# A change to a kernel

A Trainium2 kernel in raw Bass. Each change is traced through the code before it is run; then its result is given, and at the end why.

## The inputs

From the reference program:

~~~python
kernel_name = 'mk_decoder_postln_d2_seqx_r8_d1acb9'
~~~

The reference program's inputs, by name, type and shape:

~~~text
x: float32 [16, 128, 256]
ctx_2048: float32 [16, 128, 256]
L0_attn_W_in: float32 [256, 1156]
L0_attn_conv_w: float32 [640, 4]
L0_attn_conv_b: float32 [640]
L0_attn_dt_bias: float32 [4]
L0_attn_A_log: float32 [4]
L0_attn_D: float32 [4]
L0_attn_norm_w: float32 [512]
L0_attn_W_out: float32 [512, 256]
L0_xattn_Wq: float32 [512, 256]
L0_xattn_Wk: float32 [256, 64]
L0_xattn_Wv: float32 [256, 64]
L0_xattn_Wsk: float32 [256, 64]
L0_xattn_Wsv: float32 [256, 64]
L0_xattn_Wo: float32 [256, 256]
L0_ffn_weight: float8_e4m3fn [256, 256]
L0_ffn_weight_scale: float32 []
L0_ffn_input_scale: bfloat16 []
L1_attn_W_Q: float32 [16, 128, 256]
L1_attn_W_K: float32 [16, 128, 256]
L1_attn_W_V: float32 [16, 128, 256]
L1_attn_W_O: float32 [16, 256, 128]
L1_xattn_time_decay: float32 [256]
L1_xattn_time_first: float32 [256]
L1_ffn_w1: float32 [1024, 256]
L1_ffn_g1: float32 [256]
L1_ffn_w2: float32 [1024, 256]
L1_ffn_g2: float32 [256]
L1_ffn_w3: float32 [256, 1024]
L1_ffn_g3: float32 [1024]
~~~

## The kernel

This version passes the check below. Parts that the changes do not touch are left out, as marked.

~~~python
from contextlib import ExitStack
import concourse.bass as bass
from concourse import mybir
F32 = mybir.dt.float32
BF16 = mybir.dt.bfloat16
I32 = mybir.dt.int32
U8 = mybir.dt.uint8
FP8 = mybir.dt.float8e4
ACT = mybir.ActivationFunctionType
ALU = mybir.AluOpType
AX_X = mybir.AxisListType.X
B, T, D = 16, 128, 256
KD = D // 128
DI, DS, NH = 512, 64, 4
NCH = (DI + 2 * DS) // 128
ZX = 2 * DI + 2 * DS + NH
XH, XG, XD = 32, 8, 8
XR = XH // XG
AH, AE = 16, 128
FF = 1024
KF = FF // 128
MASKED = -1e30
ROUND = 1.5 * 2.0 ** 23
ATANH_HALF = 0.5493061443340549
LN_EPS, SSM_EPS, RMS_EPS = 1e-5, 1e-5, 1e-8
class Step:
    def __init__(self, t, parity, peeled):
        self.t, self.parity, self.peeled = t, parity, peeled
    def due(self, lag):
        if self.peeled:
            return [(self.t - lag, (self.t - lag) % 2)] if 0 <= self.t - lag < B else []
        return [(self.t - lag, (self.parity - lag) % 2)]
def pipeline(eng, step, depth):
    head = depth + 2 + depth % 2
    for t in range(head):
        step(Step(t, t % 2, True))
    with eng.Fori(head // 2, B // 2) as pair:
        t = pair * 2
        step(Step(t, 0, False))
        step(Step(t + 1, 1, False))
    for t in range(B, B + depth):
        step(Step(t, t % 2, True))
def need(eng, sem, value):
    if isinstance(value, int) and value <= 0:
        return
    eng.wait_ge(sem, value)
def decoder(nc, a):
    idle = {}
    def settle(eng):
        if eng.engine not in idle:
            idle[eng.engine] = nc.alloc_semaphore(f"idle_{len(idle)}")
        eng.sem_inc(idle[eng.engine], 1)
    ctx = ExitStack()
    with ctx:
        def sb(name, shape, dt=F32):
            return ctx.enter_context(nc.sbuf_tensor(name, shape, dt))
        def sem(name):
            return ctx.enter_context(nc.semaphore(name))
        bank = [ctx.enter_context(nc.psum_tensor(f"bank{n}", [128, 512], F32)) for n in range(8)]
        x_res = sb("x_res", [128, B, D])
        ident = sb("ident", [128, 128])
        identb = sb("identb", [128, 128], BF16)
        le = sb("le", [128, 128])
        gt = sb("gt", [128, 128])
        ones = sb("ones", [128, 128])
        mask_q = sb("mask_q", [128, 2, 2 * T], BF16)
# ... lines 67 to 72 stand in the diff
        k_tok = sb("k_tok", [128, 2, XG, 2, 64], BF16)
        v_init = sb("v_init", [128, 2, 2, XG, 32])
        w_in = sb("w_in", [128, KD, ZX])
        w_out = sb("w_out", [128, DI // 128, D])
        conv_w = sb("conv_w", [128, NCH, 4])
        conv_b = sb("conv_b", [128, NCH])
        norm_w = sb("norm_w", [128, DI // 128])
        dt_bias = sb("dt_bias", [1, NH])
        neg_a = sb("neg_a", [128, NH])
        d_row = sb("d_row", [128, NH])
        wq_x = sb("wq_x", [128, 2 * KD, D])
        wkv_x = sb("wkv_x", [128, 2, KD, 128])
        wo_x = sb("wo_x", [128, KD, D])
        w8 = sb("w8", [128, KD, D], FP8)
        w8b = sb("w8b", [128, KD, D], BF16)
        s_w = sb("s_w", [128, 1])
        s_xb = sb("s_xb", [128, 1], BF16)
        s_x = sb("s_x", [128, 3])
        wkvd = sb("wkvd", [128, KD, 2])
        dec = sb("dec", [128, KD])
        eu = sb("eu", [128, KD])
        g12 = sb("g12", [128, 2, D])
        g3 = sb("g3", [128, FF])
        wt1 = sb("wt1", [128, KD, FF], BF16)
        wt2 = sb("wt2", [128, KD, FF], BF16)
        wt3 = sb("wt3", [128, KF, D], BF16)
        tern = sb("tern", [128, 3, 8])
        cf = sb("cf", [128, 3])
        big = sb("big", [128, 4 * AH * AE * KD])
        wqk_a = big[:, 0:2 * KD * AH * AE].rearrange("p (w k n) -> p w k n", w=2, k=KD)
        wv_a = big[:, 2 * KD * AH * AE:3 * KD * AH * AE].rearrange("p (k n) -> p k n", k=KD)
        wo_a = big[:, 3 * KD * AH * AE:].rearrange("p (h n) -> p h n", h=AH)
        raw = [big[:, n * 2048:(n + 1) * 2048] for n in range(3)]
        tmp_lt = big[:, 3 * 2048:4 * 2048]
        w8t = tmp_lt[:, 0:KD * D]
        w8m = tmp_lt[:, KD * D:KD * D + KD * D // 4].bitcast(U8)
        work = sb("work", [128, 13312])
        room = [0]
        def take(shape, dt=F32):
            n = 1
            for s in shape:
                n *= s
            words = n if dt != BF16 else n // 2
            v = work[:, room[0]:room[0] + words]
            room[0] += words
            assert room[0] <= 13312, room[0]
            if dt != F32:
                v = v.bitcast(dt)
            if len(shape) == 1:
                return v
            names = "abcdef"[:len(shape)]
            return v.rearrange(f"p ({' '.join(names)}) -> p {' '.join(names)}", **dict(zip(names, shape)))
        res = sb("res", [128, 2, D])
        stats = sb("stats", [128, 2, 6])
        mv = sb("mv", [128, 2, 2])
        rstd = sb("rstd", [128, 2, 2])
        s_const = sem("s_const")
        s_ready = sem("s_ready")
# ... lines 131 to 139 left out
        def ln_stats(dve, ph, i, p):
# ... lines 141 to 144 left out
            settle(dve)
            nc.vector.bn_aggr(mv[:, p, :], stats[:, p, :]).then_inc(ln_sum[ph], 1)
        def ln_power(pool, ph, i, p):
            need(pool, ln_sum[ph], 3 * i + 3)
            need(pool, ln_done[ph], i - 1)
            settle(pool)
            nc.gpsimd.tensor_scalar(rstd[:, p, 0:1], mv[:, p, 1:2], LN_EPS, 1.0, ALU.add, ALU.mult)\
# ... lines 152 to 155 left out
        def ln_apply(dve, ph, i, p):
            need(dve, ln_rstd[ph], 2 * i + 2)
            nc.vector.tensor_scalar(x_res[:, i, :] if isinstance(i, int) else x_res[:, bass.ds(i, 1), :],
                                    res[:, p, :] if isinstance(i, int) else res[:, p:p + 1, :],
                                    mv[:, p, 0:1], rstd[:, p, 1:2],
                                    ALU.subtract, ALU.mult).then_inc(ln_done[ph], 1)
# ... lines 162 to 202 left out
        def mamba_sync(sp):
# ... lines 204 to 208 left out
            pipeline(sp, step, 0)
        def mamba_tensor(pe):
# ... lines 211 to 261 left out
            pipeline(pe, step, 2)
        def mamba_scalar(act):
            def step(st):
                for i, p in st.due(0):
# ... lines 266 to 273 left out
                    nc.scalar.activation(dts[:, p, 2, :], dts[:, p, 0, :], ACT.Exp, scale=-1.0).then_inc(m_ev, 1)
# ... lines 275 to 277 left out
                    nc.scalar.activation(ez[:, p, :], bank[1][:, :], ACT.Exp, scale=-1.0).then_inc(m_ev, 1)
                    need(act, m_ev, 8 * i + 5)
                    nc.scalar.activation(dts[:, p, 3, :], dts[:, p, 2, :], ACT.Ln, bias=1.0).then_inc(m_ev, 1)
                for i, p in st.due(1):
                    need(act, m_c, 3 * i + 1)
                    need(act, m_mix, 4 * i)
                    nc.scalar.activation(decay.rearrange("p a b -> p (a b)"), bank[5][:, :], ACT.Exp).then_inc(m_dec, 1)
                for i, p in st.due(0):
                    need(act, m_conv, 20 * i + 20)
                    need(act, m_silu, 4 * i - 4)
                    nc.scalar.activation(ev[:, p, :, :], cv[:, p, :, :], ACT.Exp, scale=-1.0).then_inc(m_exp, 1)
                for i, p in st.due(1):
# ... lines 290 to 292 left out
                    nc.scalar.activation(sq, yg[:, p, :], ACT.Square, accum_out=ms[:, p, 0:1]).then_inc(m_sq, 1)
# ... lines 294 to 296 left out
            pipeline(act, step, 1)
        def mamba_gpsimd(pool):
            def step(st):
                for i, p in st.due(0):
                    need(pool, m_ev, 8 * i + 8)
                    need(pool, m_mix, 4 * i - 4)
                    settle(pool)
                    nc.gpsimd.tensor_tensor(dts[:, p, 4, :], dts[:, p, 1, :], dts[:, p, 3, :], ALU.add).then_inc(m_dt, 1)
# ... lines 305 to 310 left out
                    nc.gpsimd.tensor_scalar(ez[:, p, :], ez[:, p, :], 1.0, 1.0, ALU.add, ALU.mult).then_inc(m_one, 1)
                    need(pool, m_exp, i + 1)
                    settle(pool)
                    nc.gpsimd.tensor_scalar(ev[:, p, :, :], ev[:, p, :, :], 1.0, 1.0, ALU.add, ALU.mult).then_inc(m_onec, 1)
                for i, p in st.due(1):
                    need(pool, m_sq, i + 1)
                    need(pool, ln_sum["mamba"], 3 * i - 5)
                    settle(pool)
                    nc.gpsimd.tensor_scalar(ms[:, p, 1:2], ms[:, p, 0:1], 1.0 / DI, SSM_EPS, ALU.mult, ALU.add).then_inc(m_rs, 1)
# ... lines 320 to 323 left out
            pipeline(pool, step, 2)
        def mamba_vector(dve):
            def step(st):
                for i, p in st.due(0):
                    need(dve, m_ev, 8 * i + 2)
                    need(dve, m_exp, i - 1)
                    for k in range(4):
                        for c in range(NCH):
                            x_k = pad[:, p, c, 1 + k:1 + k + T]
                            if k == 0:
                                nc.vector.tensor_scalar(cv[:, p, c, :], x_k, conv_w[:, c, 0:1], conv_b[:, c:c + 1],
                                                        ALU.mult, ALU.add).then_inc(m_conv, 1)
                            else:
                                need(dve, m_conv, 20 * i + NCH * (k - 1) + c + 1)
                                nc.vector.scalar_tensor_tensor(cv[:, p, c, :], x_k, conv_w[:, c, k:k + 1], cv[:, p, c, :],
                                                               ALU.mult, ALU.add).then_inc(m_conv, 1)
                    need(dve, m_one, i + 1)
                    nc.vector.reciprocal(ez[:, p, :], ez[:, p, :]).then_inc(m_gate, 1)
# ... lines 342 to 356 left out
                for i, p in st.due(2):
# ... lines 358 to 360 left out
                    nc.vector.scalar_tensor_tensor(res[:, p:p + 1, :], bank[6][:, 256:512].unsqueeze(1), ms[:, p, 2:3], row(x_res, i),
                                                   ALU.mult, ALU.add).then_inc(ln_sum["mamba"], 1)
                    ln_stats(dve, "mamba", i, p)
                for i, p in st.due(1):
# ... lines 365 to 368 left out
                    nc.vector.tensor_tensor(yg[:, p, :], bank[7][:, :], xd_m, ALU.add).then_inc(m_yg, 1)
# ... lines 370 to 372 left out
                for i, p in st.due(0):
                    need(dve, m_onec, i + 1)
                    nc.vector.reciprocal(ev[:, p, :, :], ev[:, p, :, :]).then_inc(m_silu, 1)
# ... lines 376 to 382 left out
            pipeline(dve, step, 2)
# ... lines 384 to 430 left out
        def cross_sync(sp):
# ... lines 432 to 437 left out
            pipeline(sp, step, 0)
        def cross_tensor(pe):
# ... lines 440 to 542 left out
            pipeline(pe, step, 3)
        def cross_scalar(act):
            act.wait_ge(ln_done["mamba"], B)
            def step(st):
# ... lines 547 to 569 left out
                for i, p in st.due(0):
                    need(act, c_pj, i + 1)
                    need(act, c_sp, 10 * i)
                    nc.scalar.activation(q_f, bank[3][:, 0:D], ACT.Copy, scale=float(XD) ** -0.5).then_inc(c_pe, 1)
                    nc.scalar.copy(k_f, bank[3][:, D:D + 128].rearrange("p (s g d) -> p s g d", s=2, g=XG)).then_inc(c_pe, 1)
                for i, p in st.due(2):
                    for s in range(2):
                        need(act, c_pv, 2 * i - 1 + s)
                        for c in range(2):
                            need(act, c_st, 4 * i + 2 * s + c + 1)
                            for j in range(XR):
                                nc.scalar.activation(pT[s][:, c, :, j, :], bank[4 + j][:, :].rearrange("p (g t) -> p g t", g=4), ACT.Exp)\
                                    .then_inc(c_ex, 1)
            pipeline(act, step, 3)
        def cross_gpsimd(pool):
            pool.wait_ge(ln_done["mamba"], B)
            def step(st):
                for i, p in st.due(0):
                    need(pool, c_xt, i - 1)
                    need(pool, ln_done["mamba"], i + 1)
                    settle(pool)
# ... lines 591 to 595 left out
                    settle(pool)
# ... lines 597 to 599 left out
                    settle(pool)
                    nc.gpsimd.tensor_tensor(q_rh, q_h, q_tok[:, p, :, 0:XD], ALU.subtract).then_inc(c_sp, 1)
                    need(pool, c_sp, 10 * i + 2)
                    settle(pool)
# ... lines 604 to 606 left out
                    settle(pool)
                    nc.gpsimd.tensor_tensor(q_tok[:, p, :, 5 * XD:6 * XD], q_rh, q_tok[:, p, :, 3 * XD:4 * XD], ALU.subtract).then_inc(c_sp, 1)
# ... lines 609 to 614 left out
                    settle(pool)
# ... lines 616 to 619 left out
                    settle(pool)
                    nc.gpsimd.tensor_tensor(k_rh, k_h, k_t[:, :, 0:XD], ALU.subtract).then_inc(c_sp, 1)
                    need(pool, c_sp, 10 * i + 7)
                    settle(pool)
# ... lines 624 to 626 left out
                    settle(pool)
                    nc.gpsimd.tensor_tensor(k_t[:, :, 2 * XD:3 * XD], k_rh, k_t[:, :, XD:2 * XD], ALU.subtract).then_inc(c_sp, 1)
                    need(pool, c_sp, 10 * i + 9)
                    settle(pool)
# ... lines 631 to 633 left out
            pipeline(pool, step, 3)
        def cross_vector(dve):
            dve.wait_ge(ln_done["mamba"], B)
            def step(st):
                for i, p in st.due(3):
                    need(dve, c_nt, i)
                    for s in range(2):
                        o = bank[6 + s][:, :].rearrange("p (j g d) -> p j g d", j=XR, d=32)
                        need(dve, c_ot, 2 * i + s + 1)
                        nc.vector.reciprocal(rc[:, s, :, :].unsqueeze(3), o[:, :, :, XD:XD + 1]).then_inc(c_on, 1)
# ... lines 644 to 652 left out
                for i, p in st.due(3):
                    need(dve, c_wo, i + 1)
                    need(dve, ln_done["cross"], i - 1)
                    nc.vector.tensor_tensor(res[:, p:p + 1, :], bank[5][:, 0:D].unsqueeze(1), row(x_res, i), ALU.add)\
                        .then_inc(ln_sum["cross"], 1)
                    ln_stats(dve, "cross", i, p)
                for i, p in st.due(1):
                    for n in range(4):
                        need(dve, c_s, 4 * i + n + 1)
                        for j in range(XR):
                            nc.vector.tensor_reduce(mx[:, p, 2 * n:2 * n + 2, j], bank[j][:, :].rearrange("p (g k) -> p g k", g=2),
                                                    AX_X, ALU.max).then_inc(c_mx, 1)
# ... lines 665 to 668 left out
                    nc.vector.tensor_tensor(own[:, 0, :], neg_pos[:, :], mx_h, ALU.subtract).then_inc(c_qmm, 1)
                    nc.vector.tensor_tensor(part[0], neg_pos[:, :], mx_h, ALU.subtract).then_inc(c_qmm, 1)
                    need(dve, c_qmm, 5 * i + 2)
                    nc.vector.tensor_tensor(own[:, 1, :], own[:, 0, :], part[0], ALU.subtract).then_inc(c_qmm, 1)
                    nc.vector.tensor_tensor(part[1], own[:, 0, :], part[0], ALU.subtract).then_inc(c_qmm, 1)
                    need(dve, c_qmm, 5 * i + 4)
                    nc.vector.tensor_tensor(part[2], own[:, 1, :], part[1], ALU.subtract).then_inc(c_qmm, 1)
# ... lines 676 to 684 left out
            pipeline(dve, step, 3)
# ... lines 686 to 695 left out
        def fp8_tensor(pe):
# ... lines 697 to 711 left out
            pipeline(pe, step, 2)
        def fp8_scalar(act):
# ... lines 714 to 720 left out
            pipeline(act, step, 0)
        def fp8_gpsimd(pool):
# ... lines 723 to 726 left out
            pipeline(pool, step, 0)
        def fp8_vector(dve):
            dve.wait_ge(ln_done["cross"], B)
            def step(st):
                for i, p in st.due(2):
                    need(dve, f_o, i + 1)
                    need(dve, ln_done["fp8"], i - 1)
                    nc.vector.scalar_tensor_tensor(res[:, p:p + 1, :], bank[1][:, 0:D].unsqueeze(1), s_x[:, 2:3], row(x_res, i),
                                                   ALU.mult, ALU.add).then_inc(ln_sum["fp8"], 1)
                    ln_stats(dve, "fp8", i, p)
                for i, p in st.due(0):
# ... lines 738 to 748 left out
                    nc.vector.tensor_tensor(f_s[:, p, :], f_c[:, p, :], f_e[:, p, :], ALU.add).then_inc(f_quant, 1)
                    need(dve, f_quant, 6 * i + 5)
                    nc.vector.tensor_tensor(f_q[:, p, :], f_s[:, p, :], f_e[:, p, :], ALU.subtract).then_inc(f_quant, 1)
                for i, p in st.due(2):
                    ln_apply(dve, "fp8", i, p)
            pipeline(dve, step, 2)
# ... lines 755 to 785 left out
        def causal_tensor(pe):
# ... lines 787 to 847 left out
            pipeline(pe, step, 1)
        def causal_scalar(act):
            act.wait_ge(ln_done["fp8"], B)
            def step(st):
# ... lines 852 to 856 left out
                for n in range(GR + 2):
                    for i, p in attn if n < GR else []:
                        need(act, a_mx, 4 * i + n + 1)
                        need(act, a_t, 4 * i + n - 1)
                        for j in range(4):
                            nc.scalar.activation(a_p[:, n % 2, j, :], bank[0][:, j * T:(j + 1) * T], ACT.Exp,
                                                 bias=a_m[:, n % 2, j:j + 1], accum_out=a_sum[:, n % 2, j:j + 1]).then_inc(a_ex, 1)
                    for i, p in proj if n < GR else []:
                        need(act, a_qk, 4 * i + n + 1)
                        need(act, a_s, 4 * i - 4 + n + 1)
                        nc.scalar.activation(a_q[:, 4 * n:4 * n + 4, :].rearrange("p a b -> p (a b)"), bank[1][:, :], ACT.Copy,
                                             scale=float(AE) ** -0.5).then_inc(a_qe, 1)
# ... lines 869 to 877 left out
            pipeline(act, step, 1)
        def causal_gpsimd(pool):
            pool.wait_ge(ln_done["fp8"], B)
            def step(st):
                for i, p in st.due(0):
                    need(pool, a_xt, i - 1)
                    settle(pool)
# ... lines 885 to 892 left out
            pipeline(pool, step, 2)
        def causal_vector(dve):
            dve.wait_ge(ln_done["fp8"], B)
            def step(st):
                proj, attn = st.due(0), st.due(1)
                for i, p in st.due(2):
                    need(dve, a_o, i + 1)
                    need(dve, ln_done["causal"], i - 1)
                    nc.vector.tensor_tensor(res[:, p:p + 1, :], bank[6][:, 0:D].unsqueeze(1), row(x_res, i), ALU.add)\
                        .then_inc(ln_sum["causal"], 1)
                    ln_stats(dve, "causal", i, p)
                for n in range(GR + 1):
                    for i, p in attn if n < GR else []:
                        need(dve, a_s, 4 * i + n + 1)
                        need(dve, a_ex, 16 * i + 4 * n - 4)
                        nc.vector.tensor_reduce(a_m[:, n % 2, :], bank[0][:, :].rearrange("p (j k) -> p j k", j=4), AX_X, ALU.max,
# ... lines 909 to 913 left out
                    for i, p in attn if n < GR else []:
                        need(dve, a_ex, 16 * i + 4 * n + 4)
                        need(dve, a_nm, 4 * i + n - 1)
                        nc.vector.reciprocal(a_r[:, n % 2, :], a_sum[:, n % 2, :]).then_inc(a_rc, 1)
# ... lines 918 to 924 left out
            pipeline(dve, step, 2)
# ... lines 926 to 941 left out
        def wkv_sync(sp):
# ... lines 943 to 947 left out
            pipeline(sp, step, 0)
        def wkv_tensor(pe):
# ... lines 950 to 961 left out
                        last = nc.tensor.transpose(bank[1][:, k * T:(k + 1) * T], w_yT[:, p, k, :], ident[:, :])
                    last.then_inc(w_yt, 1)
            pipeline(pe, step, 1)
        def wkv_scalar(act):
            act.wait_ge(ln_done["causal"], B)
            act.wait_ge(w_set, 4)
            def step(st):
                for i, p in st.due(0):
                    need(act, w_xt, i + 1)
                    need(act, w_kv, 6 * i - 6)
                    nc.scalar.activation(w_in4[:, p, 1, :, 1:SEG], bank[0][:, 0:D].rearrange("p (k t) -> p k t", k=KD), ACT.Exp).then_inc(w_e, 1)
            pipeline(act, step, 0)
        def wkv_gpsimd(pool):
            pool.wait_ge(ln_done["causal"], B)
            nc.gpsimd.memset(w_in4[:, :, :, :, :].rearrange("p a b c d -> p (a b c) d")[:, :, 0:1], 0.0).then_inc(w_set, 1)
            nc.gpsimd.memset(w_dec[:, :, :, 0:1].rearrange("p a b c -> p (a b) c"), 0.0).then_inc(w_set, 1)
            def step(st):
                for i, p in st.due(0):
                    need(pool, w_xt, i - 1)
                    settle(pool)
                    nc.gpsimd.tensor_copy(w_x[:, p:p + 1, :], row(x_res, i)).then_inc(w_xs, 1)
                for i, p in st.due(1):
                    ln_power(pool, "wkv", i, p)
            pipeline(pool, step, 1)
        def wkv_vector(dve):
            dve.wait_ge(ln_done["causal"], B)
            for k in range(KD):
                nc.vector.tensor_scalar(w_dec[:, :, k, 1:SEG], ones[:, :].unsqueeze(1).to_broadcast([128, 2, T]), dec[:, k:k + 1], None, ALU.mult)\
                    .then_inc(w_set, 1)
            dve.wait_ge(w_set, 4)
            def step(st):
                for i, p in st.due(0):
                    need(dve, w_e, i + 1)
                    need(dve, w_cl[p], 8 * (i - p) + 16)
                    nc.vector.tensor_tensor(w_in4[:, p, 0, :, 1:SEG], w_in4[:, p, 1, :, 1:SEG], w_cT[:, p, :, :], ALU.mult).then_inc(w_kv, 1)
                    need(dve, w_kv, 6 * i + 1)
                    nc.vector.tensor_tensor_scan(w_sum.rearrange("p a b c -> p (a b c)"), w_dec.rearrange("p a b c -> p (a b c)"),
                                                 w_in4[:, p, :, :, :].rearrange("p a b c -> p (a b c)"), 0.0, ALU.mult, ALU.add).then_inc(w_kv, 1)
                    need(dve, w_kv, 6 * i + 2)
                    for k in range(KD):
                        nc.vector.scalar_tensor_tensor(w_nd[:, :, k, :], w_in4[:, p, :, k, 1:SEG], eu[:, k:k + 1], w_sum[:, :, k, 0:T],
                                                       ALU.mult, ALU.add).then_inc(w_kv, 1)
                    need(dve, w_kv, 6 * i + 4)
                    nc.vector.reciprocal(w_nd[:, 1, :, :], w_nd[:, 1, :, :]).then_inc(w_kv, 1)
                    need(dve, w_kv, 6 * i + 5)
                    need(dve, w_yt, i - 1)
                    nc.vector.tensor_tensor(w_yT[:, p, :, :], w_nd[:, 0, :, :], w_nd[:, 1, :, :], ALU.mult).then_inc(w_kv, 1)
                for i, p in st.due(1):
                    need(dve, w_yt, i + 1)
                    need(dve, ln_done["wkv"], i - 1)
                    nc.vector.tensor_tensor(res[:, p:p + 1, :], bank[1][:, 0:D].unsqueeze(1), row(x_res, i), ALU.add)\
                        .then_inc(ln_sum["wkv"], 1)
                    ln_stats(dve, "wkv", i, p)
                for i, p in st.due(2):
                    ln_apply(dve, "wkv", i, p)
# ... lines 1017 to 1023 stand in the diff
        g_q = take([2, 2, D], BF16)
        g_qT = take([2, 2 * KD, T], BF16)
# ... lines 1026 to 1031 stand in the diff
        g_rs = sem("g_rs")
        g_gx = sem("g_gx")
        g_f = sem("g_f")
        g_qz = sem("g_qz")
        g_t = sem("g_t")
# ... lines 1037 to 1049 stand in the diff
        def ffn_sync(sp):
            sp.wait_ge(ln_done["wkv"], B)
            def step(st):
                for i, p in st.due(0):
                    need(sp, ln_done["ffn"], i + 1)
                    sp.dma_start(row(a["out"], i), row(x_res, i)).then_inc(s_out, 16)
            pipeline(sp, step, 0)
            sp.wait_ge(s_out, 16 * B)
        def ffn_tensor(pe):
# ... lines 1059 to 1124 stand in the diff
                for i, p in st.due(0):
                    need(pool, g_ms, i + 1)
                    settle(pool)
# ... lines 1128 to 1153 stand in the diff
                    need(dve, g_gx, 5 * i + 2)
                    nc.vector.tensor_reduce(col(p, AM1, 2), g_x, AX_X, ALU.max, apply_absolute_value=True).then_inc(g_gx, 1)
# ... lines 1156 to 1217 stand in the diff
        s_tot = sem("s_tot")
        s_log = sem("s_log")
        s_dec = sem("s_dec")
        s_clamp = sem("s_clamp")
        def prepare_mamba_vector(dve):
            dve.wait_ge(s_const, 16 * MAMBA_LOADS)
            dve.wait_ge(s_neg, 1)
            nc.vector.tensor_scalar(neg_a[:, :], neg_a[:, :], -1.0, None, ALU.mult).then_inc(s_ready, 1)
            for k in range(4):
                nc.vector.tensor_scalar(w_out[:, k, :], w_out[:, k, :], norm_w[:, k:k + 1], None, ALU.mult).then_inc(s_ready, 1)
        def prepare_vector(dve):
            dve.wait_ge(s_later, 16 * LATER_LOADS)
            steps = [0]
            def link(ins):
                steps[0] += 1
                ins.then_inc(s_tern, 1)
                dve.wait_ge(s_tern, steps[0])
            for m in range(3):
                link(nc.vector.tensor_reduce(tern[:, m, 0:1], raw[m], AX_X, ALU.add, apply_absolute_value=True))
            assert steps[0] == 3
            nc.vector.tensor_scalar(eu[:, :], wkvd[:, :, 1], 60.0, -60.0, ALU.min, ALU.max).then_inc(s_clamp, 1)
            bits = w8[:, :, :].rearrange("p a b -> p (a b)").bitcast(U8)
            link(nc.vector.tensor_scalar(w8m[:, :], bits, 0x7F, None, ALU.bitwise_and))
            link(nc.vector.tensor_scalar(w8t[:, :], w8m[:, :], 120.0, None, ALU.is_ge))
            link(nc.vector.scalar_tensor_tensor(w8m[:, :], w8t[:, :], -8.0, bits, ALU.mult, ALU.add))
            link(nc.vector.scalar_tensor_tensor(w8b[:, :, :].rearrange("p a b -> p (a b)"), w8t[:, :], 1.0, w8m[:, :].bitcast(FP8),
                                                ALU.add, ALU.mult))
            link(nc.vector.tensor_copy(s_x[:, 0:1], s_xb[:, :]))
            link(nc.vector.reciprocal(s_x[:, 1:2], s_x[:, 0:1]))
            link(nc.vector.tensor_tensor(s_x[:, 2:3], s_x[:, 0:1], s_w[:, :], ALU.mult))
            dve.wait_ge(s_tot, 1)
            link(nc.vector.tensor_scalar(tern[:, :, 1], bank[7][:, 0:3], 1.0 / (D * FF), None, ALU.mult))
            link(nc.vector.tensor_scalar(tern[:, :, 2], tern[:, :, 1], 1e-8, ATANH_HALF, ALU.add, ALU.mult))
            link(nc.vector.tensor_scalar(tern[:, :, 3], tern[:, :, 2], -1.0, None, ALU.mult))
            dve.wait_ge(s_log, 2)
            link(nc.vector.tensor_tensor(cf[:, :], tern[:, :, 4], tern[:, :, 5], ALU.subtract))
            link(nc.vector.tensor_scalar(cf[:, :], cf[:, :], 0.5, None, ALU.mult))
            for m, wt in enumerate((wt1, wt2, wt3)):
                link(nc.vector.tensor_scalar(tmp_lt, raw[m], tern[:, m, 3:4], None, ALU.is_lt))
                link(nc.vector.scalar_tensor_tensor(wt[:, :, :].rearrange("p a b -> p (a b)"), raw[m], tern[:, m, 2:3], tmp_lt,
                                                    ALU.is_gt, ALU.subtract))
            assert steps[0] == PREP_STEPS
        def prepare_tensor(pe):
            pe.wait_ge(s_tern, 3)
            pe.wait_ge(ln_done["mamba"], B)
            for m in range(3):
                last = nc.tensor.matmul(bank[7][:, m:m + 1], ones[:, :], tern[:, m, 0:1], start=True, stop=True)
            last.then_inc(s_tot, 1)
        def prepare_scalar(act):
            act.wait_ge(s_later, 16 * LATER_LOADS)
            nc.scalar.activation(dec[:, :], wkvd[:, :, 0], ACT.Exp).then_inc(s_dec, 1)
            act.wait_ge(s_clamp, 1)
            nc.scalar.activation(eu[:, :], eu[:, :], ACT.Exp).then_inc(s_dec, 1)
            act.wait_ge(s_dec, 2)
            nc.scalar.activation(dec[:, :], dec[:, :], ACT.Exp, scale=-1.0).then_inc(s_dec, 1)
            act.wait_ge(s_tern, 11)
            nc.scalar.activation(tern[:, :, 4], tern[:, :, 1], ACT.Ln, bias=1.0).then_inc(s_log, 1)
            nc.scalar.activation(tern[:, :, 5], tern[:, :, 1], ACT.Ln, bias=1.0, scale=-1.0).then_inc(s_log, 1)
        @block.sync
        def _(sp):
            for dst, src in ((x_res, "x"), (w_in, "W_in"), (ident, "ident"), (le, "le"), (gt, "gt"), (ones, "ones"),
                             (conv_w, "conv_w"), (conv_b, "conv_b"), (norm_w, "norm_w"), (dt_bias, "dt_bias"), (w_out, "W_out")):
                sp.dma_start(dst[tuple(slice(None) for _ in dst.shape)], a[src]).then_inc(s_const, 16)
            sp.dma_start(neg_a[:, :], a["A_log"].to_broadcast([128, NH])).then_inc(s_const, 16)
            sp.dma_start(d_row[:, :], a["D"].to_broadcast([128, NH])).then_inc(s_const, 16)
            mamba_sync(sp)
            sp.wait_ge(s_tern, PREP_STEPS)
            for w, src in enumerate(("WQ", "WK")):
                sp.dma_start(wqk_a[:, w, :, :], a[src]).then_inc(s_big, 16)
            sp.dma_start(wv_a, a["WV"]).then_inc(s_big, 16)
            cross_sync(sp)
            sp.wait_ge(ln_done["cross"], B)
            sp.dma_start(wo_a, a["WO"]).then_inc(s_big, 16)
            wkv_sync(sp)
            ffn_sync(sp)
# ... lines 1293 to 1298 stand in the diff
                pool.dma_start(dst[tuple(slice(None) for _ in dst.shape)], a[src]).then_inc(s_later, 16)
            for dst, src in ((q_tok[:, 0, :, :], "q_init"), (q_tok[:, 1, :, :], "q_init"), (k_tok[:, :, :, :, :], "k_init"),
                             (own_pos[:, :, :], "own_pos"), (v_init[:, 0, :, :, :], "v_init"), (v_init[:, 1, :, :, :], "v_init"),
                             (neg_pos[:, :], "neg_pos"), (raw[0], "w1"), (raw[1], "w2"), (raw[2], "w3")):
                pool.dma_start(dst, a[src]).then_inc(s_later, 16)
            for dst, src in ((s_w[:, :], "ws"), (s_xb[:, :], "is"), (g12[:, 0, :], "g1"), (g12[:, 1, :], "g2"), (g3[:, :], "g3")):
                pool.dma_start(dst, a[src].to_broadcast(list(dst.shape))).then_inc(s_later, 16)
            pool.dma_start(s_x[:, 0:1], a["ws"].to_broadcast([128, 1])).then_inc(s_later, 16)
            pool.wait_ge(s_ready, MAMBA_READY)
            pool.wait_ge(s_const, 16 * MAMBA_LOADS)
            mamba_gpsimd(pool)
            pool.wait_ge(s_later, 16 * LATER_LOADS)
            cross_gpsimd(pool)
            fp8_gpsimd(pool)
            causal_gpsimd(pool)
            wkv_gpsimd(pool)
            ffn_gpsimd(pool)
        @block.scalar
        def _(act):
            act.wait_ge(s_const, 16 * MAMBA_LOADS)
            nc.scalar.activation(neg_a[:, :], neg_a[:, :], ACT.Exp).then_inc(s_neg, 1)
            act.wait_ge(s_ready, MAMBA_READY)
            mamba_scalar(act)
            prepare_scalar(act)
            cross_scalar(act)
            fp8_scalar(act)
            causal_scalar(act)
            wkv_scalar(act)
            ffn_scalar(act)
        @block.tensor
        def _(pe):
            pe.wait_ge(s_const, 16 * MAMBA_LOADS)
            pe.wait_ge(s_ready, MAMBA_READY)
            mamba_tensor(pe)
            pe.wait_ge(s_later, 16 * LATER_LOADS)
            prepare_tensor(pe)
            cross_tensor(pe)
            fp8_tensor(pe)
            causal_tensor(pe)
            wkv_tensor(pe)
            ffn_tensor(pe)
        @block.vector
        def _(dve):
            prepare_mamba_vector(dve)
            dve.wait_ge(s_ready, MAMBA_READY)
            mamba_vector(dve)
            prepare_vector(dve)
            cross_vector(dve)
            fp8_vector(dve)
            causal_vector(dve)
            wkv_vector(dve)
            ffn_vector(dve)
def constants(np, bf16):
    n = np.arange(128)
    eye = np.eye(128, dtype=np.float32)
# ... lines 1354 to 1379 left out
def kernel(**inputs):
# ... lines 1381 to 1392 left out
    arrays = {
# ... lines 1394 to 1405 left out
        "g1": w["L1_ffn_g1"][None, :], "g2": w["L1_ffn_g2"][None, :], "g3": w["L1_ffn_g3"][None, :],
# ... lines 1407 to 1415 left out
~~~

## The check

Each version is built for the chip and then run in the instruction-level simulator with its race detector on. The run must end, and the outputs must be finite and agree with the reference within bounds. A version can fail by a data race, a semaphore race, a deadlock, NaN or inf, wrong values, a read of memory that it has not written, or a refusal by the build. The simulator fills memory that was never written with NaN and refuses most reads of bytes that still belong to an earlier tile.

## Change 1, to the kernel above

~~~diff
--- before.py
+++ after.py
@@ -67,6 +67,7 @@
         mask_k = sb("mask_k", [128, 2, 4, T], BF16)
         mask_c = sb("mask_c", [128, 4, T], BF16)
         half = sb("half", [128, 1])
+        less_round = sb("less_round", [128, 1])
         neg_pos = sb("neg_pos", [128, XH])
         own_pos = sb("own_pos", [128, XH, 3], BF16)
         q_tok = sb("q_tok", [128, 2, XH, 64], BF16)
@@ -1017,7 +1018,7 @@
             pipeline(dve, step, 2)
         room[0] = 0
         g_sc = take([2, 16])
-        MSX, RSX, AM1, AM2, RC1, RC2, F1, F2, NF1, MSH, RSH, AMH, AH_, RCH, FH, SCH = range(16)
+        MSX, RSX, AM1, AM2, RC1, RC2, F1, F2, HF1, HF2, MSH, RSH, AMH, AH_, RCH, FH = range(16)
         g_junk = take([FF])
         g_junkx = take([D])
         g_x = take([2, D])
@@ -1026,6 +1027,7 @@
         g_e = take([2, FF])
         g_h2 = take([2, FF])
         g_h = take([2, FF])
+        g_hg = take([2, FF])
         g_hq = take([2, FF], BF16)
         g_hqT = take([KF, T], BF16)
         g_ms = sem("g_ms")
@@ -1037,13 +1039,14 @@
         g_te = sem("g_te")
         g_up = sem("g_up")
         g_ex = sem("g_ex")
-        g_one = sem("g_one")
         g_hh = sem("g_hh")
         g_mh = sem("g_mh")
         g_rh = sem("g_rh")
+        g_g3 = sem("g_g3")
         g_am = sem("g_am")
         g_fh = sem("g_fh")
         g_hz = sem("g_hz")
+        g_hi = sem("g_hi")
         g_th = sem("g_th")
         g_the = sem("g_the")
         g_dn = sem("g_dn")
@@ -1059,66 +1062,70 @@
             pe.wait_ge(ln_done["wkv"], B)
             bank0, bank5 = bank[0][:, :].bitcast(BF16), bank[5][:, :].bitcast(BF16)
             def step(st):
-                for i, p in st.due(0):
-                    need(pe, g_qz, 6 * i + 6)
+                for i, p in st.due(1):
+                    need(pe, g_qz, 4 * i + 4)
                     need(pe, g_te, i)
                     for k in range(2 * KD):
                         last = nc.tensor.transpose(bank0[:, k * T:(k + 1) * T], g_q[:, p, k // KD, (k % KD) * 128:(k % KD + 1) * 128], identb[:, :])
                     last.then_inc(g_t, 1)
-                for i, p in st.due(1):
-                    need(pe, g_hz, 3 * i + 3)
+                for i, p in st.due(4):
+                    need(pe, g_hi, i + 1)
                     need(pe, g_the, i)
                     for k in range(KF):
                         last = nc.tensor.transpose(bank5[:, k * T:(k + 1) * T], g_hq[:, p, k * 128:(k + 1) * 128], identb[:, :])
                     last.then_inc(g_th, 1)
-                for i, p in st.due(0):
+                for i, p in st.due(1):
                     need(pe, g_te, i + 1)
                     need(pe, g_ex, 4 * i)
-                    need(pe, g_hh, 4 * i - 2)
+                    need(pe, g_hh, 3 * i - 1)
                     for w, wt in enumerate((wt1, wt2)):
                         for n in range(2):
                             for k in range(KD):
                                 last = nc.tensor.matmul(bank[1 + 2 * w + n][:, :], g_qT[:, p, 2 * w + k, :], wt[:, k, n * 512:(n + 1) * 512],
                                                         start=k == 0, stop=k == 1)
                     last.then_inc(g_up, 1)
-                for i, p in st.due(1):
+                for i, p in st.due(4):
                     need(pe, g_the, i + 1)
                     need(pe, ln_sum["ffn"], 3 * i - 2)
                     for k in range(KF):
                         last = nc.tensor.matmul(bank[6][:, 0:D], g_hqT[:, k, :], wt3[:, k, :], start=k == 0, stop=k == KF - 1)
                     last.then_inc(g_dn, 1)
-            pipeline(pe, step, 1)
+            pipeline(pe, step, 4)
         def ffn_scalar(act):
             act.wait_ge(ln_done["wkv"], B)
             bank0, bank5 = bank[0][:, :].bitcast(BF16), bank[5][:, :].bitcast(BF16)
             def step(st):
                 for i, p in st.due(0):
-                    need(act, g_fh, 4 * i - 4)
+                    need(act, g_gx, 5 * i - 8)
                     need(act, g_ms, i)
                     settle(act)
                     nc.scalar.activation(g_junkx.unsqueeze(1), row(x_res, i), ACT.Square, accum_out=g_sc[:, p, MSX:MSX + 1]).then_inc(g_ms, 1)
-                for i, p in st.due(1):
-                    need(act, g_hh, 4 * i + 4)
-                    need(act, g_ms, i + 1)
-                    need(act, g_mh, i)
-                    nc.scalar.activation(g_junk, g_h[:, p, :], ACT.Square, accum_out=g_sc[:, p, MSH:MSH + 1]).then_inc(g_mh, 1)
-                for i, p in st.due(0):
+                for i, p in st.due(2):
+                    need(act, g_up, i + 1)
+                    need(act, g_f, 2 * i + 2)
+                    need(act, g_hh, 3 * i - 3)
+                    for n in range(2):
+                        nc.scalar.activation(g_e[:, p, n * 512:(n + 1) * 512], bank[1 + n][:, :], ACT.Tanh, scale=g_sc[:, p, HF1:HF1 + 1]).then_inc(g_ex, 1)
+                    for n in range(2):
+                        nc.scalar.activation(g_h2[:, p, n * 512:(n + 1) * 512], bank[3 + n][:, :], ACT.Copy, scale=g_sc[:, p, HF2:HF2 + 1]).then_inc(g_ex, 1)
+                for i, p in st.due(1):
                     need(act, g_t, i + 1)
                     need(act, g_up, i - 1)
                     nc.scalar.copy(g_qT[:, p, :, :].rearrange("p a b -> p (a b)"), bank0[:, 0:2 * D]).then_inc(g_te, 1)
-                for i, p in st.due(1):
+                for i, p in st.due(4):
                     need(act, g_th, i + 1)
                     need(act, g_dn, i)
                     nc.scalar.copy(g_hqT.rearrange("p a b -> p (a b)"), bank5[:, 0:FF]).then_inc(g_the, 1)
-                for i, p in st.due(0):
-                    need(act, g_up, i + 1)
-                    need(act, g_f, 3 * i + 3)
-                    need(act, g_hh, 4 * i - 4)
-                    for n in range(2):
-                        nc.scalar.activation(g_e[:, p, n * 512:(n + 1) * 512], bank[1 + n][:, :], ACT.Exp, scale=g_sc[:, p, NF1:NF1 + 1]).then_inc(g_ex, 1)
-                    for n in range(2):
-                        nc.scalar.activation(g_h2[:, p, n * 512:(n + 1) * 512], bank[3 + n][:, :], ACT.Copy, scale=g_sc[:, p, F2:F2 + 1]).then_inc(g_ex, 1)
-            pipeline(act, step, 1)
+                for i, p in st.due(3):
+                    need(act, g_hz, i + 1)
+                    need(act, g_th, i - 1)
+                    nc.scalar.activation(g_hq[:, p, :], g_hg[:, p, :], ACT.Identity, bias=less_round[:, 0:1]).then_inc(g_hi, 1)
+                for i, p in st.due(2):
+                    need(act, g_hh, 3 * i + 3)
+                    need(act, g_fh, 4 * i - 4)
+                    need(act, g_mh, i)
+                    nc.scalar.activation(g_junk, g_h[:, p, :], ACT.Square, accum_out=g_sc[:, p, MSH:MSH + 1]).then_inc(g_mh, 1)
+            pipeline(act, step, 4)
         def ffn_gpsimd(pool):
             pool.wait_ge(ln_done["wkv"], B)
             def step(st):
@@ -1128,26 +1135,48 @@
                     nc.gpsimd.tensor_scalar(g_sc[:, p, RSX:RSX + 1], g_sc[:, p, MSX:MSX + 1], 1.0 / D, RMS_EPS, ALU.mult, ALU.add).then_inc(g_rs, 1)
                     need(pool, g_rs, 2 * i + 1)
                     nc.gpsimd.tensor_tensor(g_sc[:, p, MSX:MSX + 1], g_sc[:, p, RSX:RSX + 1], half[:, 0:1], ALU.pow).then_inc(g_rs, 1)
-                for i, p in st.due(1):
+                for i, p in st.due(2):
+                    need(pool, g_hh, 3 * i + 3)
+                    need(pool, g_hi, i - 1)
+                    nc.gpsimd.tensor_tensor(g_hg[:, p, :], g_h[:, p, :], g3[:, :], ALU.mult).then_inc(g_g3, 1)
                     need(pool, g_mh, i + 1)
                     settle(pool)
                     nc.gpsimd.tensor_scalar(g_sc[:, p, RSH:RSH + 1], g_sc[:, p, MSH:MSH + 1], 1.0 / FF, RMS_EPS, ALU.mult, ALU.add).then_inc(g_rh, 1)
                     need(pool, g_rh, 2 * i + 1)
                     nc.gpsimd.tensor_tensor(g_sc[:, p, MSH:MSH + 1], g_sc[:, p, RSH:RSH + 1], half[:, 0:1], ALU.pow).then_inc(g_rh, 1)
-                for i, p in st.due(2):
+                for i, p in st.due(4):
                     ln_power(pool, "ffn", i, p)
-                for i, p in st.due(0):
-                    need(pool, g_ex, 4 * i + 2)
-                    settle(pool)
-                    nc.gpsimd.tensor_scalar(g_e[:, p, :], g_e[:, p, :], 1.0, 1.0, ALU.add, ALU.mult).then_inc(g_one, 1)
-            pipeline(pool, step, 2)
+            pipeline(pool, step, 4)
         def ffn_vector(dve):
             dve.wait_ge(ln_done["wkv"], B)
             def col(p, n, m=1):
                 return g_sc[:, p, n:n + m]
             def step(st):
+                for i, p in st.due(2):
+                    need(dve, g_ex, 4 * i + 4)
+                    need(dve, g_mh, i - 1)
+                    need(dve, g_g3, i - 1)
+                    for n in range(2):
+                        nc.vector.scalar_tensor_tensor(g_h[:, p, n * 512:(n + 1) * 512], bank[1 + n][:, :], col(p, F1),
+                                                       g_h2[:, p, n * 512:(n + 1) * 512], ALU.mult, ALU.mult).then_inc(g_hh, 1)
+                    need(dve, g_hh, 3 * i + 2)
+                    nc.vector.scalar_tensor_tensor(g_h[:, p, :], g_e[:, p, :], 1.0, g_h[:, p, :], ALU.add, ALU.mult).then_inc(g_hh, 1)
+                for i, p in st.due(3):
+                    need(dve, g_g3, i + 1)
+                    nc.vector.tensor_reduce(col(p, AMH), g_hg[:, p, :], AX_X, ALU.max, apply_absolute_value=True).then_inc(g_am, 1)
+                    need(dve, g_am, i + 1)
+                    need(dve, g_rh, 2 * i + 2)
+                    nc.vector.tensor_scalar(col(p, AH_), col(p, AMH), col(p, MSH), 1e-4, ALU.mult, ALU.max).then_inc(g_fh, 1)
+                    need(dve, g_fh, 4 * i + 1)
+                    nc.vector.reciprocal(col(p, RCH), col(p, AH_)).then_inc(g_fh, 1)
+                    need(dve, g_fh, 4 * i + 2)
+                    nc.vector.tensor_scalar(col(p, RCH), col(p, RCH), col(p, MSH), 127.0, ALU.mult, ALU.mult).then_inc(g_fh, 1)
+                    nc.vector.tensor_scalar(col(p, FH), col(p, AH_), cf[:, 2:3], 1.0 / 127.0, ALU.mult, ALU.mult).then_inc(g_fh, 1)
+                    need(dve, g_fh, 4 * i + 3)
+                    nc.vector.tensor_scalar(g_hg[:, p, :], g_hg[:, p, :], col(p, RCH), ROUND, ALU.mult, ALU.add).then_inc(g_hz, 1)
                 for i, p in st.due(0):
                     need(dve, g_rs, 2 * i + 2)
+                    need(dve, g_qz, 4 * i)
                     for w in range(2):
                         nc.vector.scalar_tensor_tensor(g_x[:, w:w + 1, :], row(x_res, i), col(p, MSX), g12[:, w:w + 1, :],
                                                        ALU.mult, ALU.mult).then_inc(g_gx, 1)
@@ -1156,62 +1185,29 @@
                     need(dve, g_gx, 5 * i + 3)
                     nc.vector.tensor_scalar(col(p, AM1, 2), col(p, AM1, 2), 1e-4, 1.0 / 127.0, ALU.max, ALU.mult).then_inc(g_gx, 1)
                     need(dve, g_gx, 5 * i + 4)
+                    need(dve, g_hh, 3 * i - 4)
                     nc.vector.reciprocal(col(p, RC1, 2), col(p, AM1, 2)).then_inc(g_gx, 1)
                     nc.vector.tensor_tensor(col(p, F1, 2), col(p, AM1, 2), cf[:, 0:2], ALU.mult).then_inc(g_f, 1)
-                    need(dve, g_f, 3 * i + 1)
-                    nc.vector.tensor_scalar(col(p, NF1), col(p, F1), -1.0, None, ALU.mult).then_inc(g_f, 1)
+                    need(dve, g_f, 2 * i + 1)
+                    nc.vector.tensor_scalar(col(p, HF1, 2), col(p, F1, 2), 0.5, None, ALU.mult).then_inc(g_f, 1)
                     need(dve, g_gx, 5 * i + 5)
                     need(dve, g_t, i - 1)
                     for w in range(2):
-                        nc.vector.tensor_scalar(g_x[:, w, :], g_x[:, w, :], col(p, RC1 + w), 127.0, ALU.mult, ALU.min).then_inc(g_qz, 1)
+                        nc.vector.tensor_scalar(g_x[:, w, :], g_x[:, w, :], col(p, RC1 + w), ROUND, ALU.mult, ALU.add).then_inc(g_qz, 1)
                     for w in range(2):
-                        need(dve, g_qz, 6 * i + 1 + w)
-                        nc.vector.tensor_scalar(g_x[:, w, :], g_x[:, w, :], -128.0, ROUND, ALU.max, ALU.add).then_inc(g_qz, 1)
-                    for w in range(2):
-                        need(dve, g_qz, 6 * i + 3 + w)
+                        need(dve, g_qz, 4 * i + 1 + w)
                         nc.vector.tensor_scalar(g_q[:, p, w, :], g_x[:, w, :], ROUND, None, ALU.subtract).then_inc(g_qz, 1)
-                    nc.vector.tensor_copy(col(p, SCH), col(p, F1)).then_inc(g_f, 1)
-                for i, p in st.due(1):
-                    need(dve, g_mh, i + 1)
-                    need(dve, g_hh, 4 * i + 4)
-                    nc.vector.tensor_tensor(g_h[:, p, :], g_h[:, p, :], g3[:, :], ALU.mult).then_inc(g_am, 1)
-                    need(dve, g_am, 2 * i + 1)
-                    nc.vector.tensor_reduce(col(p, AMH), g_h[:, p, :], AX_X, ALU.max, apply_absolute_value=True).then_inc(g_am, 1)
-                    need(dve, g_am, 2 * i + 2)
-                    need(dve, g_rh, 2 * i + 2)
-                    nc.vector.tensor_scalar(col(p, AH_), col(p, AMH), col(p, MSH), 1e-4, ALU.mult, ALU.max).then_inc(g_fh, 1)
-                    need(dve, g_fh, 4 * i + 1)
-                    nc.vector.reciprocal(col(p, RCH), col(p, AH_)).then_inc(g_fh, 1)
-                    need(dve, g_fh, 4 * i + 2)
-                    nc.vector.tensor_scalar(col(p, RCH), col(p, RCH), col(p, MSH), 127.0, ALU.mult, ALU.mult).then_inc(g_fh, 1)
-                    nc.vector.tensor_scalar(col(p, FH), col(p, AH_), cf[:, 2:3], 1.0 / 127.0, ALU.mult, ALU.mult).then_inc(g_fh, 1)
-                    need(dve, g_fh, 4 * i + 3)
-                    need(dve, g_th, i - 1)
-                    nc.vector.tensor_scalar(g_h[:, p, :], g_h[:, p, :], col(p, RCH), 127.0, ALU.mult, ALU.min).then_inc(g_hz, 1)
-                    need(dve, g_hz, 3 * i + 1)
-                    nc.vector.tensor_scalar(g_h[:, p, :], g_h[:, p, :], -128.0, ROUND, ALU.max, ALU.add).then_inc(g_hz, 1)
-                    need(dve, g_hz, 3 * i + 2)
-                    nc.vector.tensor_scalar(g_hq[:, p, :], g_h[:, p, :], ROUND, None, ALU.subtract).then_inc(g_hz, 1)
-                for i, p in st.due(0):
-                    need(dve, g_ex, 4 * i + 4)
-                    for n in range(2):
-                        nc.vector.scalar_tensor_tensor(g_h[:, p, n * 512:(n + 1) * 512], bank[1 + n][:, :], col(p, F1),
-                                                       g_h2[:, p, n * 512:(n + 1) * 512], ALU.mult, ALU.mult).then_inc(g_hh, 1)
-                    need(dve, g_one, i + 1)
-                    nc.vector.reciprocal(g_e[:, p, :], g_e[:, p, :]).then_inc(g_hh, 1)
-                    need(dve, g_hh, 4 * i + 3)
-                    nc.vector.tensor_tensor(g_h[:, p, :], g_h[:, p, :], g_e[:, p, :], ALU.mult).then_inc(g_hh, 1)
-                for i, p in st.due(1):
+                for i, p in st.due(4):
                     need(dve, g_dn, i + 1)
                     need(dve, g_fh, 4 * i + 4)
                     need(dve, ln_done["ffn"], i - 1)
                     nc.vector.scalar_tensor_tensor(res[:, p:p + 1, :], bank[6][:, 0:D].unsqueeze(1), col(p, FH), row(x_res, i),
                                                    ALU.mult, ALU.add).then_inc(ln_sum["ffn"], 1)
                     ln_stats(dve, "ffn", i, p)
-                for i, p in st.due(2):
+                for i, p in st.due(5):
                     ln_apply(dve, "ffn", i, p)
-            pipeline(dve, step, 2)
-        MAMBA_LOADS, MAMBA_READY = 13, 7
+            pipeline(dve, step, 5)
+        MAMBA_LOADS, MAMBA_READY = 13, 8
         LATER_LOADS = 25
         s_neg = sem("s_neg")
         s_tern = sem("s_tern")
@@ -1293,6 +1289,7 @@
         @block.gpsimd
         def _(pool):
             nc.gpsimd.memset(half[:, :], -0.5).then_inc(s_ready, 1)
+            nc.gpsimd.memset(less_round[:, :], -ROUND).then_inc(s_ready, 1)
             nc.gpsimd.memset(pad[:, :, :, 0:4].rearrange("p a b c -> p (a b) c"), 0.0).then_inc(s_ready, 1)
             for dst, src in ((identb, "identb"), (mask_q, "mask_q"), (mask_k, "mask_k"), (mask_c, "mask_c"), (wq_x, "x_Wq"),
                              (wkv_x, "x_Wkv"), (wo_x, "x_Wo"), (w8, "W8"), (wkvd, "wkvd")):
~~~

### Trace

1. The diff, in order.
- `less_round`, a [128,1] SBUF tensor, is added.
- The `g_sc` columns are renamed: `HF1`, `HF2` replace `NF1`, `SCH`. There are still 16.
- `g_hg` [2,FF] is taken from `work`. Semaphore `g_one` goes; `g_g3` and `g_hi` come.
- `ffn_tensor`: lags become 1 and 4, depth 4; banks 0, 1-4, 5, 6; new counts for `g_qz` and `g_hh`.
- `ffn_scalar`: Tanh replaces Exp, an Identity into `g_hq` is added, lags run 0 to 4.
- `ffn_gpsimd`: the `g3` product goes into `g_hg`; the add to `g_e` goes.
- `ffn_vector`: reordered at lags 2, 3, 0, 4, 5; clamps removed.
- `MAMBA_READY` becomes 8, with one more memset.

2. Space in `work`, in words: 32+1024+256+512 = 1824; `g_q` and `g_qT` add 512 each, 2848; `g_e`, `g_h2`, `g_h`, `g_hg` add 8192, 11040; `g_hq` 1024 and `g_hqT` 512 give 12576. The assert allows 13312. `less_round` adds 4 bytes of data outside it.

3. `s_ready`: `half`, `less_round` and `pad` memsets give 3, `neg_a` 1, `w_out` 4, total 8. `act.wait_ge(s_ready, MAMBA_READY)` therefore orders the memset before every Identity read of `less_round`.

4. Loop bounds. Depth 4 has head 6 and `Fori(3, 8)`, t = 6..15, tail 16..19. Depth 5 has head 8 and `Fori(4, 8)`, t = 8..15, tail 16..20. Lag 4 reaches i = 15 at t = 19 and lag 5 at t = 20. Inside the loops the smallest i is 2 at depth 4 and 3 at depth 5, so no looped wait value is negative.

5. Arithmetic. Old: F1·b1·F2·b3/(1+exp(-F1·b1)). New: `HF` = 0.5·F, `g_e` = tanh(F1·b1/2), `g_h2` = 0.5·F2·b3, `g_h` = b1·F1·`g_h2`·(1+`g_e`). Since sigmoid(x) = (1+tanh(x/2))/2, these agree. Do the missing clamps matter? `RC1` is 127 over max(absmax, 1e-4), so the product exceeds 127 by rounding only, and adding ROUND snaps it to 127. The `g_hg` path is the same, with `AMH` taken on `g_hg`. Identity with bias -ROUND gives an exact integer, representable in bf16; the Trainium skill states that scale and bias are one fused fp32 multiply-add before the function.

6. Counts per i: `g_gx` 2+1+1+1 = 5; `g_f` 2; `g_qz` 2+2 = 4; `g_hh` 2+1 = 3; `g_am` 1; `g_fh` 4; `g_hz`, `g_hi`, `g_g3`, `g_mh` 1; `g_ex` 4; `g_rh` 2. PE's `4 * i + 4` on `g_qz`, DVE's `g_am, i + 1`, ACT's `g_f, 2 * i + 2` match. Each of these semaphores has one incrementing engine, so no foreign increment can meet a wait. No printed line still names `g_one`, `NF1` or `SCH`.

7. Up path, i = 6. PE writes banks 1-4 after `g_ex` ≥ 24 (ACT reads of i = 5 done) and `g_hh` ≥ 17 = 3·5+2 (DVE reads of banks 1, 2 done). ACT reads after `g_up` ≥ 7. DVE reads banks 1, 2 only after `g_ex` ≥ 28, so ACT and DVE never read a bank together. Bank 0 waits `g_te, i`, bank 5 `g_the, i`, bank 6 `ln_sum` 3i-2 = 3(i-1)+1. No bank conflict.

8. Large buffers, i against i-2. `g_e`, `g_h2`: ACT waits `g_hh` 3i-3 = 3(i-2)+3, past the last reader. `g_h`: DVE waits `g_mh, i - 1` and `g_g3, i - 1`, covering ACT and Pool. `g_hg`: Pool waits `g_hi, i - 1`, so Identity(i-2) has ended; it followed `g_hz`, which follows the reduce. `g_hq`: `g_th, i - 1`. `g_hqT`, single: `g_dn, i`. `g_q`: `g_t, i - 1`. `g_qT`: `g_up, i - 1`. `g_x`, single: `g_qz, 4 * i` before overwriting.

9. Is a `g_sc` column overwritten too early, now that lags are longer? `F1` for t is written while h(t-2) needs the old value: `need(dve, g_hh, 3 * i - 4)` is 3(t-2)+2, so both readers ended. `HF1`, `HF2` are read by ACT for t-2; DVE has already passed `g_ex` 4(t-2)+4 at lag 2 of the same step. `MSX`: ACT waits `5 * i - 8` = 5(i-2)+2, both `g_x` products. `MSH`: ACT waits `g_fh` 4(i-2)+4. `RCH`(i) is written after `g_g3, i + 1`, which implies `g_hi` ≥ i-1 and thus `g_hz`(i-2). `AMH`, `AH_`: the previous step's wait on `g_fh` 4(i-1)+1 covers i-2.

10. `FH`(i) is written at step i+3, lag 3; the residual of i-2 reads it at step i+2, lag 4. No new wait names that read. The residual increments `ln_sum["ffn"]`, and `ln_stats` reads the `res` it produced. Its first lines are left out, but `bn_aggr` is followed by Pool's `ln_power`, waiting for `3 * i + 3`, and DVE has not waited on that by step i+3, lag 3. A closing wait is likely among lines 141 to 144; the printed read of `res` through `stats` would race in every phase without it. Both accesses are also on one in-order queue, reader first. No fault is shown.

11. In-engine chains. The third h operation waits `3 * i + 2`. `g_hz` waits `g_fh` 4i+3, the third operation, which finishes `RCH`. `HF` waits `g_f` 2i+1; the subtract waits `g_qz` 4i+1+w. `g_junk` is guarded by `g_mh, i`, `g_junkx` by `g_ms, i`. Each read-after-write has its semaphore, as the Trainium skill requires even on one Vector queue.

12. Deadlock, step t = 10. ACT: Square(10) needs `g_gx` 42, from DVE step 8. Tanh(8) needs up(8), PE step 9, which needs qT copy(8) from ACT step 9. DVE h(8) follows Tanh(8). Copy qT(9) needs PE transposes(9), fed by DVE step 9. Copy hqT(6) needs PE transposes(6), which need Identity(6) from ACT step 9; down(5) is PE step 9. Identity(7) needs `g_hz`(7) from DVE step 10, which needs `g_g3`(7) and `g_rh`(7) from Pool step 9, and `g_rh`(7) needs Square h(7), last in ACT step 9. Square h(8) needs h(8), ahead of it in DVE. DVE's lag 0 needs Pool rs(10), which needs Square(10), first in ACT step 10. Pool's `ln_power`(6) needs the DVE residual(6), which needs PE down(6). `ln_done` ≥ 5 is met by DVE step 9's apply of 4. No cycle. Tail steps only drop work.

13. The new Pool product has two waits and no `settle`. `settle` only increments an idle semaphore that nothing printed waits on, and the `pow` runs without one directly. The product reads `g_h` after `g_hh` 3i+3. GpSimd operands are all SBUF; Tanh and Copy read PSUM on ACT, which is allowed; every new narrow output (`g_hq`) goes to SBUF.

14. Reuse of `work` after the previous phase: all five ffn engines wait `ln_done["wkv"]` ≥ 16 before starting, `g_hg` included.

15. No fault was found. The riskiest new access is the overwrite of `F1` and `HF1` with readers two iterations behind, closed by `need(dve, g_hh, 3 * i - 4)` and `need(dve, g_ex, 4 * i + 4)`. The residual doubt is the unseen start of `ln_stats`. The forecast is a pass.

Verdict before the run: it passes the check (chance of passing: 85 in 100).

### Result

The version passed the check.

## Why change 1 passed

A near version failed with a data race:

~~~text
RaceCondition: Single-core race (core 0)
WRITE(work) without proper synchronization with prior op READ(work) which is DVE instruction #1799, but this WRITE is only synchronized with DVE instructions through #1798.
Prior Instruction I-9119 : DVE TensorScalarPtr wait:S[g_qz]>=1 out=[dt.bfloat16@work_set+3648:[[26624, 128], [1, 256]]] in=[dt.float32@work_set+1312:[[13312, 128], [1, 256]], 12582912] op0=AluOpType.subtract reverse0=False op1=AluOpType.bypass reverse1=False apply_transpose=False is_tensor_scalar_addr=False is_scalar_tensor_tensor=False is_tensor_tensor_scan=False negate_second_output=False  update:S[g_qz]++1
[cut]
~~~

From that version to this one:

~~~diff
--- before.py
+++ after.py
@@ -1177,4 +1177,5 @@
                 for i, p in st.due(0):
                     need(dve, g_rs, 2 * i + 2)
+                    need(dve, g_qz, 4 * i)
                     for w in range(2):
                         nc.vector.scalar_tensor_tensor(g_x[:, w:w + 1, :], row(x_res, i), col(p, MSX), g12[:, w:w + 1, :],
@@ -1185,4 +1186,5 @@
                     nc.vector.tensor_scalar(col(p, AM1, 2), col(p, AM1, 2), 1e-4, 1.0 / 127.0, ALU.max, ALU.mult).then_inc(g_gx, 1)
                     need(dve, g_gx, 5 * i + 4)
+                    need(dve, g_hh, 3 * i - 4)
                     nc.vector.reciprocal(col(p, RC1, 2), col(p, AM1, 2)).then_inc(g_gx, 1)
                     nc.vector.tensor_tensor(col(p, F1, 2), col(p, AM1, 2), cf[:, 0:2], ALU.mult).then_inc(g_f, 1)
~~~

The easiest place to break is the single-copy buffer `g_x`. The old kernel ran `g_h` for the same i at lag 0, and `need(dve, g_ex, 4 * i + 4)` could only pass after `g_te`, `g_t` and `g_qz` of that i. That chain covered the quantizing reads before the next overwrite. The change moves the transposes to lag 1 and `g_h` to lag 2, so at the start of lag 0 for i=1 no other wait covers the quantizing reads of i=0. `need(dve, g_qz, 4 * i)` replaces the chain.

The near version lacks that line. Its message names a DVE subtract that reads 256 floats at word 1312 of `work`, after 32+1024+256 words, which is `g_x` with w=0. Its wait is `g_qz` >= 1 and its output is `g_q`, so i=0. The later WRITE is not named; likely it is the first `scalar_tensor_tensor` into `g_x` for i=1. It is ordered only through #1798, one instruction short. With the new line it waits for 4.

The message supplies the rule: a reader earlier on the same DVE queue still needs a wait. The second added line, `need(dve, g_hh, 3 * i - 4)`, repeats for i=t the value 3(t-2)+2 that lag 2 already waited for in the same step. No run isolates it.

On a chip. No chip run of this version is shown, and a pass in the simulator leaves that open.

The trace in hindsight. The forecast was right. Step 8 decided it with "`g_x`, single: `g_qz, 4 * i` before overwriting", the line whose absence accompanies the near version's race. Step 15 put the main risk on `F1` and `HF1`, yet the `F1` reads were already closed by `need(dve, g_hh, 3 * i + 2)` at lag 2; the near run points to `g_x`. Step 10 rests on the left-out start of `ln_stats`, and its support "one in-order queue, reader first" closes nothing in this checker, as the near message flags such a pair. The pass settles the `FH` doubt in the simulator only.

To carry over. When a software pipeline moves consumer stages to later lags, recheck each single-copy buffer for a wait that covers the previous iteration's last read, even when reader and overwriter sit on the same DVE queue, because a cross-engine chain may have been the only cover.
